# A change to a kernel

A Trainium2 kernel in raw Bass. Each change is traced through the code before it is run; then its result is given, and at the end why.

## The inputs

From the reference program:

~~~python
kernel_name = 'mk_recurrent_d1_jaxref_r8_b64d6f'
~~~

The reference program's inputs, by name, type and shape:

~~~text
L0_attn_hidden_states: float32 [4, 512, 256]
L0_attn_W_qkv: float32 [256, 8192]
L0_attn_W_z: float32 [256, 4096]
L0_attn_W_b: float32 [256, 32]
L0_attn_W_a: float32 [256, 32]
L0_attn_conv_w: float32 [8192, 4]
L0_attn_dt_bias: float32 [32]
L0_attn_A_log: float32 [32]
L0_attn_norm_w: float32 [128]
L0_attn_W_out: float32 [4096, 256]
L0_ffn_W_router: float32 [8, 256]
L0_ffn_W_sgate: float32 [1, 256]
L0_ffn_Ws_gate_up: float32 [256, 1408]
L0_ffn_Ws_down: float32 [704, 256]
L0_ffn_We_gate_up: float32 [8, 256, 352]
L0_ffn_We_down: float32 [8, 176, 256]
~~~

## The kernel

This version passes the check below. Parts that the changes do not touch are left out, as marked.

~~~python
from contextlib import ExitStack
import numpy as np
import concourse.bass as bass
from concourse import mybir
F32 = mybir.dt.float32
BF16 = mybir.dt.bfloat16
ALU = mybir.AluOpType
ACT = mybir.ActivationFunctionType
AX = mybir.AxisListType
P = 128
BASE = 1
BATCH, T, D = 4, 512, 256
KT = D // P
NV, NK, KC = 32, 16, 4
REP = NV // NK
C = 128
NC_ = T // C
TILES = BATCH * NC_
U = REP * NC_
STEPS = NK * BATCH
UNITS = STEPS * U
E, I_MOE, I_SH = 8, 176, 704
F = E * I_MOE + I_SH
FT = -(-F // P)
NSMALL = 2 * NV + E + 1
LN_EPS, L2_EPS, RMS_EPS = 1e-5, 1e-6, 1e-6
LOG_DECAY_MIN = -110.0
ROUND = 1.5 * 2.0 ** 23
MASKED = -30000.0
LEVELS = (2, 4, 8, 16, 32, 64)
NL = len(LEVELS)
BETA, GAM, NGAM, WSUF, GAMC = range(5)
KINDS = 5
def constants():
    r, c = np.arange(P)[:, None], np.arange(P)[None, :]
    def merge(s):
        return ((r // s) % 2 == 0) & (c // s == r // s + 1)
    parts = [r == c, r <= c, r > c, np.ones((P, P), bool), (c < r) * MASKED, merge(1) * -1.0]
    parts += [merge(s) for s in LEVELS]
    parts += [np.broadcast_to(np.arange(E) - E, (P, E))]
    return np.ascontiguousarray(np.concatenate([np.asarray(x, np.float32) for x in parts], 1))
IDENT, UPTO, AFTER, ONES, HIDE, MERGE1, MERGE2 = (P * k for k in range(7))
IOTA = MERGE2 + NL * P
NCONST = IOTA + E
def prepare_block(nc, x, small_w, decay_rows, keep, g_rows, comb_rows):
    cst, xnT, prep = keep["cst"], keep["xnT"], keep["prep"]
    with ExitStack() as ctx:
        def sb(name, shape, dt=F32):
            return ctx.enter_context(nc.sbuf_tensor(name, shape, dt))
        def sem(name):
            return ctx.enter_context(nc.semaphore(name))
# ... lines 52 to 85 left out
        ps_t = [ctx.enter_context(nc.psum_tensor(f"ps_t{k}", [P, 512], F32)) for k in range(2)]
        ps_s = [ctx.enter_context(nc.psum_tensor(f"ps_s{k}", [P, 512], F32)) for k in range(2)]
        ps_g = [ctx.enter_context(nc.psum_tensor(f"ps_g{k}", [P, 512], F32)) for k in range(4)]
# ... lines 89 to 118 left out
            def link(ins):
                chain[0] += 1
                ins.then_inc(vec, 1)
                dve.wait_ge(vec, chain[0])
# ... lines 123 to 179 left out
            def pick(hot, src):
                link(nc.vector.tensor_reduce(top[:, :], src[:, :, :], AX.X, ALU.max))
                topb = top[:, :].unsqueeze(2).to_broadcast([P, TILES, E])
                link(nc.vector.tensor_tensor(hit[:, :, :], src[:, :, :], topb, ALU.is_equal))
                link(nc.vector.tensor_tensor(hit[:, :, :], hit[:, :, :], iota, ALU.mult))
                link(nc.vector.tensor_reduce(top[:, :], hit[:, :, :], AX.X, ALU.min))
                link(nc.vector.tensor_tensor(hot[:, :, :], iota, topb, ALU.is_equal))
# ... lines 187 to 198 left out
        def _(pool):
            pool.wait_ge(var_ready, 1)
            nc.gpsimd.tensor_tensor(rstd[:, :], var[:, :], expo[:, :], ALU.pow).then_inc(pow_done, 1)
# ... lines 202 to 214 left out
            def units(ap):
                return ap.rearrange("p (s u) -> p s u", u=U)
# ... lines 217 to 274 left out
def ffn_block(nc, wg_dram, wu_dram, wd_dram, keep, comb_rows):
# ... lines 276 to 284 left out
    GROUPS = ((0, 1), (1, 4), (4, 9), (9, FT))
    comb_v = comb_rows.rearrange("(t e) c -> t e c", e=E + 1)
    with ExitStack() as ctx:
        def sb(name, shape, dt=F32):
            return ctx.enter_context(nc.sbuf_tensor(name, shape, dt))
        def sem(name):
            return ctx.enter_context(nc.semaphore(name))
# ... lines 292 to 297 left out
        ps_g = [ctx.enter_context(nc.psum_tensor(f"fps_g{k}", [P, 512], F32)) for k in range(2)]
        ps_u = [ctx.enter_context(nc.psum_tensor(f"fps_u{k}", [P, 512], F32)) for k in range(2)]
        ps_o = [ctx.enter_context(nc.psum_tensor(f"fps_o{k}", [P, 512], F32)) for k in range(2)]
        w_in, wd_in, scale_in = [sem(f"ffn_w_in{k}") for k in range(len(GROUPS))], sem("wd_in"), sem("scale_in")
        g_ps, u_ps, silu_done, prod_done, hid_done = sem("g_ps"), sem("u_ps"), sem("silu_done"), sem("prod_done"), sem("hid_done")
        o_ps, gate_done = sem("o_ps"), sem("gate_done")
        block = ctx.enter_context(nc.Block())
        @block.sync
        def _(sp):
            for k, (j0, j1) in enumerate(GROUPS):
                cols = slice(j0 * P, j1 * P)
                sp.dma_start(wg[:, :, cols], wg_dram[:, :, cols]).then_inc(w_in[k], 16)
                sp.dma_start(wu[:, :, cols], wu_dram[:, :, cols]).then_inc(w_in[k], 16)
            sp.dma_start(wd[:, :, :], wd_dram).then_inc(wd_in, 16)
        @block.gpsimd
        def _(pool):
            with pool.Fori(0, BATCH) as b:
                pool.wait_ge(hid_done, b * FT + BASE)
                for j, p0, p1, e in spans:
                    src = comb_v[bass.ds(b * NC_, NC_), e, :].unsqueeze(0).to_broadcast([p1 - p0, NC_, P])
                    nc.gpsimd.dma_start(scale[p0:p1, j, :].rearrange("p (c t) -> p c t", c=NC_), src).then_inc(scale_in, 16)
        @block.scalar
        def _(act):
            act.sem_inc(silu_done, BASE)
            act.sem_inc(gate_done, BASE)
            with act.Fori(0, BATCH) as b:
                for j in range(FT):
                    act.wait_ge(g_ps, b * FT + j + 1)
                    act.wait_ge(hid_done, b * FT + max(j - 1, 0) + BASE)
                    nc.scalar.activation(silu_g[:, j % 2, :], ps_g[j % 2][:, :], ACT.Silu).then_inc(silu_done, 1)
                for c in range(NC_):
                    act.wait_ge(o_ps, b * NC_ + c + 1 + BASE)
                    nc.scalar.activation(gate[:, bass.ds(b * NC_ + c, 1), :], ps_o[c % 2][:, 0:D],
                                         ACT.Silu).then_inc(gate_done, 1)
# ... lines 332 to 371 left out
def recurrent_block(nc, x, w_in_dram, w_z_dram, w_out_dram, norm_dram, keep, g_rows, out):
    cst, xnT, prep, gate = keep["cst"], keep["xnT"], keep["prep"], keep["gate"]
    with ExitStack() as ctx:
        def sb(name, shape, dt=F32):
            return ctx.enter_context(nc.sbuf_tensor(name, shape, dt))
        def sem(name):
            return ctx.enter_context(nc.semaphore(name))
# ... lines 379 to 397 left out
        conv = sb("conv", [P, 4, T])
# ... lines 399 to 407 left out
        kw = [sb(f"kw{k}", [P, U, P]) for k in range(2)]
        scores = [sb(f"scores{k}", [P, U, C]) for k in range(2)]
# ... lines 410 to 412 left out
        inv = [sb(f"inv{k}", [P, U, C]) for k in range(2)]
        invT = sb("invT", [P, U, C])
        wneg = sb("wneg", [P, U, C])
        state = sb("state", [P, REP * P])
        resid = sb("resid", [P, REP * P])
        from_state = sb("from_state", [P, REP * P])
        upd = sb("upd", [P, REP * P])
# ... lines 420 to 427 left out
        ps = [ctx.enter_context(nc.psum_tensor(f"rps{k}", [P, 512], F32)) for k in range(8)]
        PROJ_BANK = (4, 5, 6, 7)
        ORDER = (1, 2, 3, 0)
        rows_in, cols_in, win_in, wz_in, wout_in, norm_in = (sem(s) for s in ("rows_in", "cols_in", "win_in", "wz_in", "wout_in", "norm_in"))
        init, passed = sem("init"), sem("passed")
        dt_ps, proj_ps, q_ps, k_ps, v_ps, kk_ps, w_ps, x_ps = (
            sem(s) for s in ("dt_ps", "proj_ps", "q_ps", "k_ps", "v_ps", "kk_ps", "w_ps", "x_ps"))
        z_ps, ks_ps, qs_ps, u_ps, o_ps, gT_ps, out_ps = (
            sem(s) for s in ("z_ps", "ks_ps", "qs_ps", "u_ps", "o_ps", "gT_ps", "out_ps"))
        decay_done, conv0_done, mixed_done, ksq_done, qsq_done, v_done, w_done = (
            sem(s) for s in ("decay_done", "conv0_done", "mixed_done", "ksq_done", "qsq_done", "v_done", "w_done"))
        z_done, fs_done, upd_done, osq_done, gT_done, wout_done = (
            sem(s) for s in ("z_done", "fs_done", "upd_done", "osq_done", "gT_done", "wout_done"))
        tap_done, bm1_done, b_done, m_done, kw_done, inv1_done, inv_done = (
            sem(s) for s in ("tap_done", "bm1_done", "b_done", "m_done", "kw_done", "inv1_done", "inv_done"))
        r_done, st_done, o_done, gated_done, acc_done = (sem(s) for s in ("r_done", "st_done", "o_done", "gated_done", "acc_done"))
# ... lines 444 to 446 left out
        WX = 2 * NL
        INV = 4 * NL - 2
        BS = 2 * (NL - 1)
        x_back = [t[:, :, :].rearrange("p a n -> p (a n)")[:, 0:NC_ * D] for t in (decay, bm1, conv, mixed)]
        block = ctx.enter_context(nc.Block())
        def counts(i, b):
            return lambda k: i * (k * BATCH) + k * b + BASE
        @block.sync
        def _(sp):
# ... lines 456 to 459 left out
            with sp.Fori(0, NK) as i:
# ... lines 461 to 466 left out
                for b in range(BATCH):
# ... lines 468 to 476 left out
                    sp.sem_inc(passed, 1)
                    sp.wait_ge(st_done, st_used)
                    sp.sem_inc(passed, 1)
                    sp.wait_ge(fs_done, fs_used)
                    sp.sem_inc(passed, 1)
                    sp.dma_start(cols[b % 2][:, :], prep[:, bass.ds(step, 1), :]).then_inc(cols_in, 16)
                    if b == 0:
                        z_used, out_used = sp.snap(i * (2 * BATCH) + 2 + BASE), sp.snap(i + 1)
                        sp.wait_ge(z_ps, z_used)
                        sp.sem_inc(passed, 1)
                        sp.dma_start(w_z[:, :, :], w_z_dram[bass.ds(i, 1)].rearrange("o p k n -> (o p) k n")).then_inc(wz_in, 16)
# ... lines 488 to 499 left out
        def _(pe):
            ident = cst[:, IDENT:IDENT + P]
            def scan_parts(r, n):
                def read_state(c):
                    pe.wait_ge(st_done, n(5) + (2 * c - 1))
                    pe.wait_ge(upd_done, n(4) + c)
                    pe.wait_ge(o_done, n(4) + c)
                    cs = slice(c * C, (c + 1) * C)
                    nc.tensor.matmul(ps[6][:, 0:REP * P], qkT[r][:, 1, cs], state[:, :], start=True, stop=True).then_inc(ks_ps, 1)
                    nc.tensor.matmul(ps[7][:, 0:REP * P], qkT[r][:, 0, cs], state[:, :], start=True, stop=True).then_inc(qs_ps, 1)
                def solve(c):
                    if c:
                        pe.wait_ge(r_done, n(6) + 2 * c)
                    for g in range(REP):
                        rhs = resid[:, g * P:(g + 1) * P] if c else v[r][:, g * NC_, :]
                        last = nc.tensor.matmul(ps[6][:, g * P:(g + 1) * P], inv[r][:, g * NC_ + c, :], rhs,
                                                start=True, stop=True)
                    last.then_inc(u_ps, 1)
                def attend(c):
                    pe.wait_ge(upd_done, n(4) + c + 1)
                    if c:
                        pe.wait_ge(fs_done, n(6) + 2 * c)
                    for g in range(REP):
                        last = nc.tensor.matmul(ps[7][:, g * P:(g + 1) * P], scores[r][:, g * NC_ + c, :],
                                                upd[:, g * P:(g + 1) * P], start=True, stop=True)
                    if c < NC_ - 1:
                        for g in range(REP):
                            last = nc.tensor.matmul(ps[7][:, (REP + g) * P:(REP + g + 1) * P], kw[r][:, g * NC_ + c, :],
                                                    upd[:, g * P:(g + 1) * P], start=True, stop=True)
                    last.then_inc(o_ps, 1)
                return read_state, solve, attend
            def gated_transpose(n, g):
                pe.wait_ge(gated_done, n(8) + 8)
                pe.wait_ge(inv_done, n(INV) + INV)
                for c in range(NC_):
                    last = nc.tensor.transpose(ps[2 + g][:, c * C:(c + 1) * C], gated[:, c, g * P:(g + 1) * P], ident)
                last.then_inc(gT_ps, 1)
            def project_out(n, c, loads):
                if c == 0:
                    pe.wait_ge(gT_done, n(2) + 2)
                    pe.wait_ge(wout_done, loads)
                for g in range(REP):
                    last = nc.tensor.matmul(ps[2 + c // 2][:, (c % 2) * D:(c % 2 + 1) * D],
                                            gatedT[:, g, c * C:(c + 1) * C], w_outn[:, g, :],
                                            start=(g == 0), stop=(g == REP - 1))
                if c % 2:
                    last.then_inc(out_ps, 1)
            def project_z(tb, c):
                for m in range(KT):
                    last = nc.tensor.matmul(ps[4 + c // 2][:, (c % 2) * D:(c % 2 + 1) * D],
                                            xnT[:, m, tb * T + c * C:tb * T + (c + 1) * C], w_z[:, m, :],
                                            start=(m == 0), stop=(m == KT - 1))
                if c % 2:
                    last.then_inc(z_ps, 1)
            def merge_w(n, lv, g):
                if lv == 0:
                    pe.wait_ge(bs0_done, n(2))
                    pe.wait_ge(inv1_done, n(2))
                    pe.wait_ge(m_done, n(2))
                else:
                    pe.wait_ge(bs_done, n(BS) + 2 * (lv - 1) + g + 1)
                    pe.wait_ge(inv_done, n(INV) + 4 * (lv - 1) + 2 * g + 2)
                for c in range(NC_):
                    last = nc.tensor.matmul(ps[g][:, c * C:(c + 1) * C], bs[g][lv % 2][:, c, :],
                                            invT[:, g * NC_ + c, :], start=True, stop=True)
                last.then_inc(w_ps, 1)
            def merge_x(n, lv, g, r):
                pe.wait_ge(w_done, n(WX) + 2 * lv + g + 1)
                if lv == 0:
                    pe.wait_ge(x1_done, n(2))
                    pe.wait_ge(acc_done, n(2))
                for c in range(NC_):
                    u = g * NC_ + c
                    last = nc.tensor.matmul(ps[2 + g][:, c * C:(c + 1) * C], wneg[:, u, :], inv[r][:, u, :], start=True, stop=True)
                if lv == NL - 2:
                    for c in range(NC_):
                        u = g * NC_ + c
                        last = nc.tensor.matmul(ps[g][:, c * C:(c + 1) * C], inv[r][:, u, :], wneg[:, u, :], start=True, stop=True)
                last.then_inc(x_ps, 1)
            for s in (dt_ps, proj_ps, q_ps, k_ps, v_ps, kk_ps, w_ps, x_ps,
                      z_ps, ks_ps, qs_ps, u_ps, o_ps, gT_ps, out_ps):
                pe.sem_inc(s, BASE)
            pe.wait_ge(init, 5)
            with pe.Fori(0, NK) as i:
                for b in range(BATCH):
                    p, r = b % 2, 1 - b % 2
                    n = counts(i, b)
                    read_state, solve, attend = scan_parts(r, n)
                    def differences():
                        pe.wait_ge(rows_in, n(32) - BASE + 32)
                        pe.wait_ge(z_done, n(2))
                        for g in range(REP):
                            nc.tensor.matmul(ps[4 + g][:, :], identb[:, :], hide[:, :, :].rearrange("p c t -> p (c t)"),
                                             start=True, stop=False)
                            for c in range(NC_):
                                at = slice((g * NC_ + c) * C, (g * NC_ + c + 1) * C)
                                last = nc.tensor.matmul(ps[4 + g][:, c * C:(c + 1) * C], lrow[:, at], rrow[:, at],
                                                        start=False, stop=(c == NC_ - 1))
                            last.then_inc(dt_ps, 1)
                    def project(j):
                        if j < 2:
                            pe.wait_ge(decay_done, n(2) + j + 1)
                        else:
                            pe.wait_ge(upd_done, n(4))
                            pe.wait_ge(o_done, n(4))
                        if j == ORDER[0]:
                            pe.wait_ge(win_in, i * 16 + 16)
                        for m in range(KT):
                            last = nc.tensor.matmul(ps[PROJ_BANK[j]][:, :], w_in[:, m * 4 * P + j * P:m * 4 * P + (j + 1) * P],
                                                    xnT[:, m, b * T:(b + 1) * T], start=(m == 0), stop=(m == KT - 1))
                        last.then_inc(proj_ps, 1)
                    def by_token(j):
                        pe.wait_ge(mixed_done, n(4) + ORDER.index(j) + 1)
                        src = qkT[p][:, j, :] if j < 2 else mixed[:, j - 2, :]
                        for c in range(NC_):
                            last = nc.tensor.transpose(ps[PROJ_BANK[j]][:, c * C:(c + 1) * C], src[:, c * C:(c + 1) * C], ident)
                        last.then_inc((q_ps, k_ps, v_ps, v_ps)[j], 1)
                    def k_products(j):
                        pe.wait_ge(w_done, n(WX) + WX)
                        pe.wait_ge(mixed_done, n(4) + 4)
                        for c in range(NC_):
                            cs = slice(c * C, (c + 1) * C)
                            last = nc.tensor.matmul(ps[j][:, cs], qkT[p][:, 1, cs], qkT[p][:, 1 - j, cs], start=True, stop=True)
                        last.then_inc(kk_ps, 1)
                    differences()
                    for lv in range(NL):
                        merge_w(n, lv, 0)
                        merge_w(n, lv, 1)
                        if lv == 0:
                            project(1)
                        if lv == 2:
                            by_token(1)
                        if lv == 3:
                            by_token(2)
                        if lv == 4:
                            by_token(0)
                        merge_x(n, lv, 0, r)
                        merge_x(n, lv, 1, r)
                        if lv == 0:
                            project(2)
                        if lv == 1:
# ... lines 641 to 646 left out
                    k_products(1)
                    pe.wait_ge(inv_done, n(INV) + INV)
                    pe.wait_ge(v_done, n(2) + 2)
                    loads = i + (1 if b < 2 else 2)
# ... lines 651 to 655 left out
                    read_state(1)
                    pe.wait_ge(qsq_done, n(1) + 1)
                    pe.wait_ge(wz_in, (i + (1 if b == 0 else 2)) * 16)
                    project_z(tb, 0)
                    solve(1)
# ... lines 661 to 677 left out
            for lv in range(NL):
# ... lines 679 to 681 left out
                merge_x(n, lv, 1, 1)
            pe.wait_ge(inv_done, n(INV) + INV)
            pe.wait_ge(z_done, n(2))
            for g in range(REP):
# ... lines 686 to 704 left out
        def _(act):
            def col(r, kind, u):
                return cols[r][:, kind * U + u:kind * U + u + 1]
            def chunks(ap):
                return ap.rearrange("p (c t) -> p c t", c=NC_)
            def scan_parts(r, n):
                def take_updates(c):
                    act.wait_ge(u_ps, n(4) + c + 1)
                    act.wait_ge(o_ps, n(4) + c)
                    for g in range(REP):
                        last = nc.scalar.activation(upd[:, g * P:(g + 1) * P], ps[6][:, g * P:(g + 1) * P], ACT.Copy,
                                                    scale=beta_k2[r][:, g * NC_ + c:g * NC_ + c + 1])
                    last.then_inc(upd_done, 1)
                def take_state_part(c):
                    act.wait_ge(qs_ps, n(3) + c)
                    act.wait_ge(o_done, n(4) + c)
                    for g in range(REP):
                        nc.scalar.activation(from_state[:, g * P:(g + 1) * P], ps[7][:, g * P:(g + 1) * P], ACT.Copy,
                                             scale=col(r, GAM, g * NC_ + c)).then_inc(fs_done, 1)
                def squares(c):
                    act.wait_ge(o_done, n(4) + c + 1)
                    if c == 0:
                        act.wait_ge(o_pow, n(4))
                        act.wait_ge(gT_ps, n(2) + 2)
                    for g in range(REP):
                        u = g * NC_ + c
                        last = nc.scalar.activation(gated[:, c, g * P:(g + 1) * P], o[:, c, g * P:(g + 1) * P], ACT.Square,
                                                    accum_out=o_sq[:, u:u + 1])
                    last.then_inc(osq_done, 1)
                return take_updates, take_state_part, squares
            def take_transposes(n):
                act.wait_ge(out_ps, n(2))
                for g in range(REP):
                    act.wait_ge(gT_ps, n(2) + g + 1)
                    nc.scalar.activation(gatedT[:, g, :], ps[2 + g][:, :], ACT.Copy).then_inc(gT_done, 1)
            def gate_z(n, h):
                act.wait_ge(gated_done, n(8) + 8)
                act.wait_ge(z_ps, n(2) + h + 1)
                nc.scalar.activation(z[:, 2 * h:2 * h + 2, :], ps[4 + h][:, :].rearrange("p (c d) -> p c d", c=2),
                                     ACT.Silu).then_inc(z_done, 1)
            def take_w(n, lv, g):
                act.wait_ge(w_ps, n(WX) + 2 * lv + g + 1)
                act.wait_ge(x_ps, n(WX) + max(2 * lv + g - 1, 0))
                nc.scalar.activation(wneg[:, g * NC_:(g + 1) * NC_, :], chunks(ps[g][:, :]), ACT.Copy, scale=-1.0).then_inc(w_done, 1)
            def scale_out_weights(loads):
                act.wait_ge(wout_in, loads * 16)
                nc.scalar.activation(w_outn[:, :, :], w_out[:, :, :], ACT.Copy, scale=norm_w[:, 0:1]).then_inc(wout_done, 1)
# ... lines 752 to 757 left out
            with act.Fori(0, NK) as i:
                for b in range(BATCH):
                    p, r = b % 2, 1 - b % 2
                    n = counts(i, b)
                    take_updates, take_state_part, squares = scan_parts(r, n)
                    def first_tap(j):
                        act.wait_ge(proj_ps, n(4) + ORDER.index(j) + 1)
                        act.wait_ge(mixed_done, n(4))
                        nc.scalar.activation(conv[:, j, :], ps[PROJ_BANK[j]][:, :], ACT.Copy,
                                             scale=w_in[:, KT * 4 * P + j * KC + KC - 1:KT * 4 * P + (j + 1) * KC]).then_inc(conv0_done, 1)
                    def silu(j):
                        act.wait_ge(tap_done, n(12) + 3 * ORDER.index(j) + 3)
                        if j < 2:
                            act.wait_ge(qs_ps, n(3))
                            dst = qkT[p][:, j, :]
                        else:
                            act.wait_ge(v_ps, n(2))
                            dst = mixed[:, j - 2, :]
                        nc.scalar.activation(dst, conv[:, j, :], ACT.Silu).then_inc(mixed_done, 1)
                    def squares_by_token(j):
                        if j:
                            act.wait_ge(k_ps, n(1) + 1)
                            act.wait_ge(k_pow, n(4))
                        else:
                            act.wait_ge(q_ps, n(1) + 1)
                            act.wait_ge(q_pow, n(5))
                        act.wait_ge(o_ps, n(4))
                        sums, done = ((q_sq, qsq_done), (k_sq, ksq_done))[j]
                        for c in range(NC_):
                            last = nc.scalar.activation(kw[p][:, j * NC_ + c, :], ps[4 + j][:, c * C:(c + 1) * C], ACT.Square,
                                                        accum_out=sums[:, c:c + 1])
                        last.then_inc(done, 1)
                    def take_v(j):
                        act.wait_ge(v_ps, n(2) + j + 1)
                        act.wait_ge(k_pow, n(4) + 4)
                        for c in range(NC_):
                            last = nc.scalar.activation(v[p][:, j * NC_ + c, :], ps[6 + j][:, c * C:(c + 1) * C], ACT.Copy,
                                                        scale=k_norm[:, c:c + 1])
                        last.then_inc(v_done, 1)
# ... lines 797 to 799 left out
                    for g in range(REP):
                        act.wait_ge(dt_ps, n(2) + g + 1)
                        nc.scalar.activation(decay[:, g * NC_:(g + 1) * NC_, :], chunks(ps[4 + g][:, :]), ACT.Exp).then_inc(decay_done, 1)
                    if b == 2:
                        act.wait_ge(out_ps, n(2))
                        scale_out_weights(i + 2)
                    for lv in range(NL):
# ... lines 807 to 817 left out
                            first_tap(0)
                        if lv == 3:
                            silu(3)
                            silu(0)
                        if lv == 4:
                            take_v(0)
                            squares_by_token(0)
                    take_v(1)
                    take_updates(0)
                    take_transposes(n)
                    take_state_part(1)
                    take_updates(1)
                    gate_z(n, 0)
                    squares(0)
# ... lines 832 to 854 left out
        def _(dve):
            def col(r, kind, u):
                return cols[r][:, kind * U + u:kind * U + u + 1]
            def chunks(ap):
                return ap.rearrange("p (c t) -> p c t", c=NC_)
            def scan_parts(r, n):
                def residual(c):
                    dve.wait_ge(ks_ps, n(3) + c)
                    dve.wait_ge(u_ps, n(4) + c)
                    for g in range(REP):
                        u = g * NC_ + c
                        nc.vector.scalar_tensor_tensor(resid[:, g * P:(g + 1) * P], ps[6][:, g * P:(g + 1) * P],
                                                       col(r, NGAM, u), v[r][:, u, :], ALU.mult, ALU.add).then_inc(r_done, 1)
                def output(c):
                    dve.wait_ge(o_ps, n(4) + c + 1)
                    if c < NC_ - 1:
                        dve.wait_ge(st_done, n(5) + max(2 * c - 1, 0))
                        if c:
                            for g in range(REP):
                                part = slice(g * P, (g + 1) * P)
                                nc.vector.scalar_tensor_tensor(state[:, part], state[:, part], col(r, GAMC, g * NC_ + c),
                                                               ps[7][:, (REP + g) * P:(REP + g + 1) * P],
                                                               ALU.mult, ALU.add).then_inc(st_done, 1)
                        else:
                            nc.vector.tensor_copy(state[:, :], ps[7][:, REP * P:2 * REP * P]).then_inc(st_done, 1)
                    if c:
                        dve.wait_ge(fs_done, n(6) + 2 * c)
                        nc.vector.tensor_tensor(o[:, c, :], ps[7][:, 0:REP * P], from_state[:, :], ALU.add).then_inc(o_done, 1)
                    else:
                        dve.wait_ge(osq_done, n(4))
                        nc.vector.tensor_copy(o[:, c, :], ps[7][:, 0:REP * P]).then_inc(o_done, 1)
                return residual, output
            def gating(n, g):
                dve.wait_ge(o_pow, n(4))
                dve.wait_ge(o_done, n(4))
                dve.wait_ge(z_done, n(2))
                dve.wait_ge(gT_ps, n(2))
                for c in range(NC_):
                    u = g * NC_ + c
                    part = slice(g * P, (g + 1) * P)
                    nc.vector.scalar_tensor_tensor(gated[:, c, part], o[:, c, part], o_r[:, u:u + 1], z[:, c, part],
                                                   ALU.mult, ALU.mult).then_inc(gated_done, 1)
            def add_out(n, tb, h):
                dve.wait_ge(out_ps, n(2) + h + 1)
                at = slice(tb * NC_ + 2 * h, tb * NC_ + 2 * h + 2)
                nc.vector.tensor_tensor(acc[:, at, :], ps[2 + h][:, :].rearrange("p (c d) -> p c d", c=2),
                                        acc[:, at, :], ALU.add).then_inc(acc_done, 1)
            def update_inverse(n, lv, g, r):
                us = slice(g * NC_, (g + 1) * NC_)
                dve.wait_ge(x_ps, n(WX) + 2 * lv + g + 1)
                if lv:
                    dve.wait_ge(inv_done, n(INV) + 4 * (lv - 1) + 2 * g + 2)
                nc.vector.tensor_tensor(inv[r][:, us, :], chunks(ps[2 + g][:, :]), inv[r][:, us, :], ALU.add).then_inc(inv_done, 1)
                if lv < NL - 2:
                    dve.wait_ge(inv_done, n(INV) + 4 * lv + 2 * g + 1)
                    nc.vector.transpose(invT[:, us, :], inv[r][:, us, :]).then_inc(inv_done, 1)
                elif lv == NL - 2:
                    nc.vector.tensor_tensor(invT[:, us, :], chunks(ps[g][:, :]), invT[:, us, :], ALU.add).then_inc(inv_done, 1)
            for s in (tap_done, bm1_done, b_done, m_done, kw_done, inv1_done, inv_done,
                      r_done, st_done, o_done, gated_done, acc_done):
                dve.sem_inc(s, BASE)
            nc.vector.memset(lrow[:, :], 1.0)
            nc.vector.memset(rrow[:, :], 1.0).then_inc(init, 1)
            for t in (acc, qkT[1], v[1], kw[1], scores[1], inv[1], invT, bmat, o, z, bs[0][0], bs[0][1], bs[1][0], bs[1][1]):
# ... lines 919 to 931 left out
            with dve.Fori(0, NK) as i:
                for b in range(BATCH):
# ... lines 934 to 936 left out
                    def taps(j):
                        for t in range(KC - 1):
                            shift = KC - 1 - t
                            k = 4 * KT * P + j * KC + t
                            if t == 0:
                                dve.wait_ge(conv0_done, n(4) + ORDER.index(j) + 1)
                            else:
                                dve.wait_ge(tap_done, n(12) + 3 * ORDER.index(j) + t)
                            nc.vector.scalar_tensor_tensor(conv[:, j, shift:T], ps[PROJ_BANK[j]][:, 0:T - shift], w_in[:, k:k + 1],
                                                           conv[:, j, shift:T], ALU.mult, ALU.add).then_inc(tap_done, 1)
                    def b_of_head(g, part):
                        dst, scale, done = ((bm1, decay1, bm1_done), (bmat, decay, b_done))[part]
                        for c in range(NC_):
                            u = g * NC_ + c
                            nc.vector.scalar_tensor_tensor(dst[:, u, :], ps[0][:, c * C:(c + 1) * C], beta_k2[p][:, u:u + 1],
                                                           scale[:, u, :], ALU.mult, ALU.mult).then_inc(done, 1)
                    def scores_of_head(g):
                        us = slice(g * NC_, (g + 1) * NC_)
                        dve.wait_ge(kk_ps, n(2) + 2)
                        nc.vector.tensor_tensor(scores[p][:, us, :], chunks(ps[1][:, :]), decay[:, us, :], ALU.mult).then_inc(m_done, 1)
                    def decayed_k(g):
                        for c in range(NC_):
                            u = g * NC_ + c
                            nc.vector.tensor_scalar(kw[p][:, u, :], ps[5][:, c * C:(c + 1) * C], col(p, WSUF, u), None,
                                                    ALU.mult).then_inc(kw_done, 1)
                    def first_transpose(g):
                        us = slice(g * NC_, (g + 1) * NC_)
                        dve.wait_ge(x1_done, n(2) + g + 1)
                        nc.vector.transpose(invT[:, us, :], inv[p][:, us, :]).then_inc(inv1_done, 1)
                    for lv in range(NL):
                        update_inverse(n, lv, 0, r)
                        update_inverse(n, lv, 1, r)
                        if lv == 0:
                            taps(1)
                            gating(n, 0)
                        if lv == 1:
                            taps(2)
                            gating(n, 1)
                        if lv == 2:
                            taps(3)
                        if lv == 3:
                            taps(0)
                    dve.wait_ge(cols_in, n(16) - BASE + 16)
                    dve.wait_ge(ksq_done, n(1) + 1)
                    dve.wait_ge(qsq_done, n(1) + 1)
                    decayed_k(0)
                    decayed_k(1)
                    output(0)
                    dve.wait_ge(kk_ps, n(2) + 1)
                    dve.wait_ge(decay_done, n(2) + 2)
                    dve.wait_ge(d1_done, n(2) + 2)
                    dve.wait_ge(k_pow, n(4) + 4)
# ... lines 989 to 1003 left out
                    output(3)
                    dve.wait_ge(w_ps, n(WX) + WX)
                    first_transpose(0)
                    first_transpose(1)
# ... lines 1008 to 1032 left out
            for b in range(BATCH):
                row = acc[:, b * NC_:(b + 1) * NC_, :].rearrange("p c d -> p (c d)")
                nc.vector.tensor_tensor(row, row, x_back[b], ALU.add).then_inc(final, 1)
        @block.gpsimd
        def _(pool):
            def output_norms(n, r):
                pool.wait_ge(osq_done, n(4) + 4)
                pool.wait_ge(gated_done, n(8) + 8)
                nc.gpsimd.tensor_tensor(o_t[:, :], o_sq[:, :], q_mean2[r][:, :], ALU.mult).then_inc(o_pow, 1)
                pool.wait_ge(o_pow, n(4) + 1)
                nc.gpsimd.tensor_tensor(o_t[:, :], o_t[:, :], eps8[:, :], ALU.add).then_inc(o_pow, 1)
                pool.wait_ge(o_pow, n(4) + 2)
                nc.gpsimd.tensor_tensor(o_n[:, :], o_t[:, :], mhalf8[:, :], ALU.pow).then_inc(o_pow, 1)
                pool.wait_ge(o_pow, n(4) + 3)
                nc.gpsimd.tensor_tensor(o_r[:, :], o_n[:, :], q_scale[r][:, :], ALU.mult).then_inc(o_pow, 1)
            def masked(dst, src, g, at):
                mask = cst[:, at:at + P].unsqueeze(1).to_broadcast([P, NC_, P])
                return nc.gpsimd.tensor_tensor(dst, src[:, g * NC_:(g + 1) * NC_, :], mask, ALU.mult)
            def mask_level(n, lv, g):
                pool.wait_ge(w_ps, n(WX) + (2 * (lv - 2) + g + 1 if lv > 1 else 0))
                masked(bs[g][lv % 2][:, :, :], bmat, g, MERGE2 + lv * P).then_inc(bs_done, 1)
# ... lines 1054 to 1060 left out
                    def two_heads(small):
                        return small[:, :].unsqueeze(1).to_broadcast([P, REP, NC_])
                    def by_head(row):
                        return row.rearrange("p (g c) -> p g c", g=REP)
                    def k_norms():
                        pool.wait_ge(ksq_done, n(1) + 1)
                        pool.wait_ge(v_done, n(2))
                        pool.wait_ge(upd_done, n(4))
                        pool.wait_ge(cols_in, n(16) - BASE + 16)
                        nc.gpsimd.tensor_tensor(k_t[:, :], k_sq[:, :], eps8[:, 0:NC_], ALU.add).then_inc(k_pow, 1)
                        pool.wait_ge(k_pow, n(4) + 1)
                        nc.gpsimd.tensor_tensor(k_norm[:, :], k_t[:, :], half4[:, :], ALU.pow).then_inc(k_pow, 1)
                        nc.gpsimd.tensor_tensor(k_inv2[:, :], k_t[:, :], mone4[:, :], ALU.pow).then_inc(k_pow, 1)
                        pool.wait_ge(k_pow, n(4) + 3)
                        nc.gpsimd.tensor_tensor(by_head(beta_k2[p][:, :]), by_head(cols[p][:, BETA * U:(BETA + 1) * U]),
                                                two_heads(k_inv2), ALU.mult).then_inc(k_pow, 1)
                    def q_norms():
                        pool.wait_ge(qsq_done, n(1) + 1)
                        nc.gpsimd.tensor_tensor(q_t[:, :], q_sq[:, :], eps8[:, 0:NC_], ALU.add).then_inc(q_pow, 1)
                        pool.wait_ge(q_pow, n(5) + 1)
                        nc.gpsimd.tensor_tensor(q_rinv[:, :], q_t[:, :], mhalf8[:, 0:NC_], ALU.pow).then_inc(q_pow, 1)
                        pool.wait_ge(q_pow, n(5) + 2)
                        nc.gpsimd.tensor_tensor(by_head(q_scale[p][:, :]), two_heads(q_rinv), by_head(scale8[:, :]),
                                                ALU.mult).then_inc(q_pow, 1)
                        nc.gpsimd.tensor_tensor(q_t[:, :], q_rinv[:, :], q_rinv[:, :], ALU.mult).then_inc(q_pow, 1)
                        pool.wait_ge(q_pow, n(5) + 4)
                        nc.gpsimd.tensor_tensor(by_head(q_mean2[p][:, :]), two_heads(q_t), by_head(inv128[:, :]),
                                                ALU.mult).then_inc(q_pow, 1)
# ... lines 1089 to 1116 left out
_INS = ["x", "small_w", "decay_rows", "consts", "ffn_gate", "ffn_up", "ffn_down", "w_in", "w_z", "w_out", "norm_w"]
def program(nc, a, out):
    with ExitStack() as ctx:
        def sb(name, shape):
            return ctx.enter_context(nc.sbuf_tensor(name, shape, F32))
# ... lines 1122 to 1128 left out
        g_rows = nc.dram_tensor("g_rows", [4, UNITS * C], F32).ap()
        comb_rows = nc.dram_tensor("comb_rows", [TILES * (E + 1), P], F32).ap()
# ... lines 1131 to 1133 left out
def kernel(**inputs):
# ... lines 1135 to 1137 left out
    def rows(w):
        return w.reshape(KT, P, -1).transpose(1, 0, 2)
    def padded(w):
        return np.concatenate([w, np.zeros((FT * P - F,) + w.shape[1:], w.dtype)])
    def by_unit(row):
        return np.broadcast_to(row.reshape(NK, 1, REP, 1), (NK, BATCH, REP, NC_)).reshape(UNITS)
# ... lines 1144 to 1151 left out
    def up_or_gate(k):
        return padded(np.concatenate([gu_e[:, :, k * I_MOE:(k + 1) * I_MOE].transpose(0, 2, 1).reshape(E * I_MOE, D),
                                      gu_s[:, k * I_SH:(k + 1) * I_SH].T])).T
# ... lines 1155 to 1170 left out
    for name in _INS:
        arr = np.ascontiguousarray(data[name])
        arrays[f"in_{name}"] = arr
        aps[name] = nc.dram_tensor(f"in_{name}", arr.shape, mybir.dt.from_np(arr.dtype), kind="ExternalInput").ap()
    out = nc.dram_tensor("out", [BATCH, T, D], F32, kind="ExternalOutput").ap()
# ... lines 1176 to 1179 left out
~~~

## The check

Each version is built for the chip and then run in the instruction-level simulator with its race detector on. The run must end, and the outputs must be finite and agree with the reference within bounds. A version can fail by a data race, a semaphore race, a deadlock, NaN or inf, wrong values, a read of memory that it has not written, or a refusal by the build. The simulator fills memory that was never written with NaN and refuses most reads of bytes that still belong to an earlier tile.

## Change 1, to the kernel above

~~~diff
--- before.py
+++ after.py
@@ -432,8 +432,8 @@
         init, passed = sem("init"), sem("passed")
         dt_ps, proj_ps, q_ps, k_ps, v_ps, kk_ps, w_ps, x_ps = (
             sem(s) for s in ("dt_ps", "proj_ps", "q_ps", "k_ps", "v_ps", "kk_ps", "w_ps", "x_ps"))
-        z_ps, ks_ps, qs_ps, u_ps, o_ps, gT_ps, out_ps = (
-            sem(s) for s in ("z_ps", "ks_ps", "qs_ps", "u_ps", "o_ps", "gT_ps", "out_ps"))
+        y_ps, z_ps, ks_ps, qs_ps, u_ps, s_ps, o_ps, gT_ps, out_ps = (
+            sem(s) for s in ("y_ps", "z_ps", "ks_ps", "qs_ps", "u_ps", "s_ps", "o_ps", "gT_ps", "out_ps"))
         decay_done, conv0_done, mixed_done, ksq_done, qsq_done, v_done, w_done = (
             sem(s) for s in ("decay_done", "conv0_done", "mixed_done", "ksq_done", "qsq_done", "v_done", "w_done"))
         z_done, fs_done, upd_done, osq_done, gT_done, wout_done = (
@@ -503,9 +503,9 @@
                 def read_state(c):
                     pe.wait_ge(st_done, n(5) + (2 * c - 1))
                     pe.wait_ge(upd_done, n(4) + c)
-                    pe.wait_ge(o_done, n(4) + c)
                     cs = slice(c * C, (c + 1) * C)
                     nc.tensor.matmul(ps[6][:, 0:REP * P], qkT[r][:, 1, cs], state[:, :], start=True, stop=True).then_inc(ks_ps, 1)
+                    pe.wait_ge(o_done, n(4) + c)
                     nc.tensor.matmul(ps[7][:, 0:REP * P], qkT[r][:, 0, cs], state[:, :], start=True, stop=True).then_inc(qs_ps, 1)
                 def solve(c):
                     if c:
@@ -519,13 +519,14 @@
                     pe.wait_ge(upd_done, n(4) + c + 1)
                     if c:
                         pe.wait_ge(fs_done, n(6) + 2 * c)
-                    for g in range(REP):
-                        last = nc.tensor.matmul(ps[7][:, g * P:(g + 1) * P], scores[r][:, g * NC_ + c, :],
-                                                upd[:, g * P:(g + 1) * P], start=True, stop=True)
                     if c < NC_ - 1:
                         for g in range(REP):
                             last = nc.tensor.matmul(ps[7][:, (REP + g) * P:(REP + g + 1) * P], kw[r][:, g * NC_ + c, :],
                                                     upd[:, g * P:(g + 1) * P], start=True, stop=True)
+                        last.then_inc(s_ps, 1)
+                    for g in range(REP):
+                        last = nc.tensor.matmul(ps[7][:, g * P:(g + 1) * P], scores[r][:, g * NC_ + c, :],
+                                                upd[:, g * P:(g + 1) * P], start=True, stop=True)
                     last.then_inc(o_ps, 1)
                 return read_state, solve, attend
             def gated_transpose(n, g):
@@ -558,7 +559,7 @@
                     pe.wait_ge(m_done, n(2))
                 else:
                     pe.wait_ge(bs_done, n(BS) + 2 * (lv - 1) + g + 1)
-                    pe.wait_ge(inv_done, n(INV) + 4 * (lv - 1) + 2 * g + 2)
+                    pe.wait_ge(inv_done, n(INV) + 4 * (lv - 1) + 2 * g + (2 if lv < NL - 1 else 1))
                 for c in range(NC_):
                     last = nc.tensor.matmul(ps[g][:, c * C:(c + 1) * C], bs[g][lv % 2][:, c, :],
                                             invT[:, g * NC_ + c, :], start=True, stop=True)
@@ -568,16 +569,19 @@
                 if lv == 0:
                     pe.wait_ge(x1_done, n(2))
                     pe.wait_ge(acc_done, n(2))
-                for c in range(NC_):
-                    u = g * NC_ + c
-                    last = nc.tensor.matmul(ps[2 + g][:, c * C:(c + 1) * C], wneg[:, u, :], inv[r][:, u, :], start=True, stop=True)
+                if lv == NL - 1:
+                    pe.wait_ge(inv_done, n(INV) + 4 * (lv - 1) + 2 * g + 2)
                 if lv == NL - 2:
                     for c in range(NC_):
                         u = g * NC_ + c
                         last = nc.tensor.matmul(ps[g][:, c * C:(c + 1) * C], inv[r][:, u, :], wneg[:, u, :], start=True, stop=True)
+                    last.then_inc(y_ps, 1)
+                for c in range(NC_):
+                    u = g * NC_ + c
+                    last = nc.tensor.matmul(ps[2 + g][:, c * C:(c + 1) * C], wneg[:, u, :], inv[r][:, u, :], start=True, stop=True)
                 last.then_inc(x_ps, 1)
             for s in (dt_ps, proj_ps, q_ps, k_ps, v_ps, kk_ps, w_ps, x_ps,
-                      z_ps, ks_ps, qs_ps, u_ps, o_ps, gT_ps, out_ps):
+                      y_ps, z_ps, ks_ps, qs_ps, u_ps, s_ps, o_ps, gT_ps, out_ps):
                 pe.sem_inc(s, BASE)
             pe.wait_ge(init, 5)
             with pe.Fori(0, NK) as i:
@@ -631,7 +635,7 @@
                             by_token(1)
                         if lv == 3:
                             by_token(2)
-                        if lv == 4:
+                        if lv == 5:
                             by_token(0)
                         merge_x(n, lv, 0, r)
                         merge_x(n, lv, 1, r)
@@ -763,6 +767,8 @@
                     def first_tap(j):
                         act.wait_ge(proj_ps, n(4) + ORDER.index(j) + 1)
                         act.wait_ge(mixed_done, n(4))
+                        act.wait_ge(ksq_done, n(1))
+                        act.wait_ge(qsq_done, n(1))
                         nc.scalar.activation(conv[:, j, :], ps[PROJ_BANK[j]][:, :], ACT.Copy,
                                              scale=w_in[:, KT * 4 * P + j * KC + KC - 1:KT * 4 * P + (j + 1) * KC]).then_inc(conv0_done, 1)
                     def silu(j):
@@ -781,10 +787,9 @@
                         else:
                             act.wait_ge(q_ps, n(1) + 1)
                             act.wait_ge(q_pow, n(5))
-                        act.wait_ge(o_ps, n(4))
                         sums, done = ((q_sq, qsq_done), (k_sq, ksq_done))[j]
                         for c in range(NC_):
-                            last = nc.scalar.activation(kw[p][:, j * NC_ + c, :], ps[4 + j][:, c * C:(c + 1) * C], ACT.Square,
+                            last = nc.scalar.activation(conv[:, j, c * C:(c + 1) * C], ps[4 + j][:, c * C:(c + 1) * C], ACT.Square,
                                                         accum_out=sums[:, c:c + 1])
                         last.then_inc(done, 1)
                     def take_v(j):
@@ -821,8 +826,8 @@
                             silu(0)
                         if lv == 4:
                             take_v(0)
-                            squares_by_token(0)
-                    take_v(1)
+                            take_v(1)
+                    squares_by_token(0)
                     take_updates(0)
                     take_transposes(n)
                     take_state_part(1)
@@ -866,8 +871,8 @@
                         nc.vector.scalar_tensor_tensor(resid[:, g * P:(g + 1) * P], ps[6][:, g * P:(g + 1) * P],
                                                        col(r, NGAM, u), v[r][:, u, :], ALU.mult, ALU.add).then_inc(r_done, 1)
                 def output(c):
-                    dve.wait_ge(o_ps, n(4) + c + 1)
                     if c < NC_ - 1:
+                        dve.wait_ge(s_ps, n(3) + c + 1)
                         dve.wait_ge(st_done, n(5) + max(2 * c - 1, 0))
                         if c:
                             for g in range(REP):
@@ -877,6 +882,7 @@
                                                                ALU.mult, ALU.add).then_inc(st_done, 1)
                         else:
                             nc.vector.tensor_copy(state[:, :], ps[7][:, REP * P:2 * REP * P]).then_inc(st_done, 1)
+                    dve.wait_ge(o_ps, n(4) + c + 1)
                     if c:
                         dve.wait_ge(fs_done, n(6) + 2 * c)
                         nc.vector.tensor_tensor(o[:, c, :], ps[7][:, 0:REP * P], from_state[:, :], ALU.add).then_inc(o_done, 1)
@@ -901,15 +907,16 @@
                                         acc[:, at, :], ALU.add).then_inc(acc_done, 1)
             def update_inverse(n, lv, g, r):
                 us = slice(g * NC_, (g + 1) * NC_)
-                dve.wait_ge(x_ps, n(WX) + 2 * lv + g + 1)
                 if lv:
                     dve.wait_ge(inv_done, n(INV) + 4 * (lv - 1) + 2 * g + 2)
+                if lv == NL - 2:
+                    dve.wait_ge(y_ps, n(2) + g + 1)
+                    nc.vector.tensor_tensor(invT[:, us, :], chunks(ps[g][:, :]), invT[:, us, :], ALU.add).then_inc(inv_done, 1)
+                dve.wait_ge(x_ps, n(WX) + 2 * lv + g + 1)
                 nc.vector.tensor_tensor(inv[r][:, us, :], chunks(ps[2 + g][:, :]), inv[r][:, us, :], ALU.add).then_inc(inv_done, 1)
                 if lv < NL - 2:
                     dve.wait_ge(inv_done, n(INV) + 4 * lv + 2 * g + 1)
                     nc.vector.transpose(invT[:, us, :], inv[r][:, us, :]).then_inc(inv_done, 1)
-                elif lv == NL - 2:
-                    nc.vector.tensor_tensor(invT[:, us, :], chunks(ps[g][:, :]), invT[:, us, :], ALU.add).then_inc(inv_done, 1)
             for s in (tap_done, bm1_done, b_done, m_done, kw_done, inv1_done, inv_done,
                       r_done, st_done, o_done, gated_done, acc_done):
                 dve.sem_inc(s, BASE)
@@ -967,19 +974,19 @@
                         update_inverse(n, lv, 0, r)
                         update_inverse(n, lv, 1, r)
                         if lv == 0:
+                            gating(n, 0)
                             taps(1)
-                            gating(n, 0)
                         if lv == 1:
                             taps(2)
-                            gating(n, 1)
                         if lv == 2:
                             taps(3)
                         if lv == 3:
                             taps(0)
-                    dve.wait_ge(cols_in, n(16) - BASE + 16)
-                    dve.wait_ge(ksq_done, n(1) + 1)
-                    dve.wait_ge(qsq_done, n(1) + 1)
-                    decayed_k(0)
+                        if lv == 4:
+                            gating(n, 1)
+                            dve.wait_ge(cols_in, n(16) - BASE + 16)
+                            dve.wait_ge(ksq_done, n(1) + 1)
+                            decayed_k(0)
                     decayed_k(1)
                     output(0)
                     dve.wait_ge(kk_ps, n(2) + 1)
~~~

### Trace

1. Hunks in order.
 - New semaphores y_ps and s_ps.
 - `read_state`: the o_done wait moves behind the ps[6] matmul.
 - `attend`: the kw matmuls into ps[7] columns 256..511 come first and raise s_ps; the scores matmuls into columns 0..255 follow and raise o_ps.
 - `merge_w`: the last level waits for one inv_done less.
 - `merge_x`: a new inv_done wait at level 5; at level 4 the ps[g] product goes first and raises y_ps.
 - Both new semaphores get the BASE increment.
 - `by_token(0)` moves from level 4 to level 5.
 - `first_tap` gains ksq_done and qsq_done waits.
 - `squares_by_token` writes conv instead of kw and loses its o_ps wait.
 - ACT: take_v(1) moves into level 4, squares_by_token(0) behind the loop.
 - DVE `output`: the state update waits for s_ps; the o_ps wait moves behind it.
 - `update_inverse`: at level 4 invT is updated first, on y_ps.
 - DVE loop: gating(0), gating(1) and decayed_k(0) move; a qsq_done wait goes.

2. Semaphore counts. s_ps rises for c = 0, 1, 2, three per step. The wait is `n(3) + c + 1`; at i=0, b=0 that is 2, 3, 4 over BASE 1, and at i=0, b=1 it is 5, 6, 7. y_ps rises twice per step, at level 4 for g = 0, 1; `n(2) + g + 1` gives 2 and 3 in the first step. Both are raised by PE alone. The counts agree.

3. `read_state(c)`. Does the ps[6] write need o_done? Before it, ps[6] was read by `take_updates(c-1)`, which `upd_done, n(4) + c` covers. `residual(c-1)` read it before r_done, and solve(c-1) waited on r_done ahead of that update. state[:, :] is complete by `st_done, n(5) + (2 * c - 1)`: for c=1, one copy; for c=2, three; for c=3, five. The ps[7] write still sits behind o_done. This hunk is ordered.

4. Level 4 and 5 of the inverse. By then inv_done has 16 increments in the step (four levels of four). Level 4 now gives: 17 invT g=0, 18 inv g=0, 19 invT g=1, 20 inv g=1. merge_w(5, g) waits for 16 + 2g + 1, that is 17 and 19: invT ready and ps[g] read out. merge_x(5, g) waits for 18 and 20, so inv is written and ps[2+g] is read out. DVE at level 5 also waits for 18 and 20 and raises 21 and 22, equal to INV = 22.

5. Is there an overlap in those banks? After y_ps for g=0, DVE reads ps[0] while PE writes ps[2], then ps[1] and ps[3]. merge_w(5,0) writes ps[0] only after 17. The banks are separate. invT was last read by merge_w(4, g), ahead of y_ps on PE, whose matmuls complete in program order. wneg is rewritten by take_w(5, g) after x_ps reaches 2*5+g-1 = 9 or 10, that is, after merge_x(4, g). This holds.

6. conv as scratch. conv[:, j] is last read by silu(j) on ACT, and by_token(j) waits for that mixed_done before q_ps or k_ps is raised. The next step's first_tap waits for `ksq_done, n(1)` and `qsq_done, n(1)`, covering the previous writes. The final load of x_back into conv lies in omitted lines, so its wait cannot be read.

7. kw without the o_ps wait. kw[p] was read by the previous step's attend(0..2). DVE's own output(3) of that step waited for all four o_ps before decayed_k runs. decayed_k reads ps[5] after ksq_done, after ACT's reads of ps[5]. The qsq_done wait formerly kept ACT's squares(0) out of kw, and those now go to conv, so the removal is harmless.

8. Moved work on ACT, PE and DVE. by_token(0) at level 5 writes ps[4] after four mixed_done; squares_by_token(0) follows the loop and needs q_ps, which PE raises before merge_x(5). PE asks for qsq_done only before project_z(0), and solve(0) does not appear to need it in the printed lines. gating(1) at level 4 waits on previous-step counts only; gated_transpose waits for `gated_done, n(8) + 8` and for all inv_done. decayed_k(0) at level 4 needs squares_by_token(1), whose place on ACT is omitted. No cycle shows in the printed lines.

9. Now `attend` against `output`. PE issues for c = 0, 1, 2:
`ps[7][:, (REP + g) * P:(REP + g + 1) * P]` for g = 0, 1 (columns 256..511), then `last.then_inc(s_ps, 1)`, then `ps[7][:, g * P:(g + 1) * P]` for g = 0, 1 (columns 0..255), then o_ps. DVE now does
`dve.wait_ge(s_ps, n(3) + c + 1)` and reads ps[7] columns 256..511, by tensor_copy at c=0 and by scalar_tensor_tensor at c=1, 2. Only after that does it wait for o_ps.
Is anything holding the scores matmuls until that read ends? Before them PE waits only for upd_done and, if c, fs_done, both ahead of the kw matmuls. Between the s_ps increment and the scores matmuls there is no wait. The DVE side waits for s_ps and for an older st_done; neither implies the scores matmuls are done.

10. The bytes are disjoint (1024 bytes each), so is this harmless? ps[7] is `[P, 512]` F32, exactly one 2 KiB bank, and both accesses cover all 128 partitions. The Trainium skill's PSUM page says a TensorE write and a VectorE read in one bank and quadrant at the same time raise PSUM_COLLISION, disjoint columns included, and that ordering has to be by bank. The hardware does not arbitrate. The old code avoided this because DVE's single o_ps wait came after all matmuls of attend.

11. Does the overlap happen at run time? At c=0 of the first step, s_ps reaches 2 when the second kw matmul completes. The scores matmuls are already queued on PE, 128 columns each, and write ps[7] right then, while DVE wakes and reads a 256-column slice. The same recurs at c=1 and c=2 of every step. The pair is unordered on any schedule, and likely to overlap.

12. The rest of `output`: st_done now may precede o_done, so read_state(c+1) writes ps[6] while DVE reads ps[7]; different banks. o is copied after o_ps, as before.

13. Weighing: counts, inverse reordering, conv scratch and kw reuse close. The one fault is the DVE read of ps[7]'s upper half against PE's writes to its lower half, a bank conflict between two engines with no ordering, met at the first output(0). Values would stay right if only bytes were compared, which leaves some chance of a pass. The forecast is a race reported on that PSUM bank.

Verdict before the run: it fails with a data race (chance of passing: 17 in 100).

### Result

The version failed with a data race.

~~~text
PsumBankConflict: PSUM bank conflict (core 0): DVE READ(rps7) and the earlier PE WRITE(rps7) both use PSUM bank 7, partitions 0-31, and nothing orders them: the earlier instruction is PE instruction #778 and engine DVE is only synchronized with PE instructions through #776.
Prior Instruction I-1753 :  PE Matmult out=[dt.float32@rps7_set+128:[[512, 128], [1, 128]]] in=[dt.float32@upd_set+128:[[256, 128], [1, 128]], dt.float32@scores1_set+512:[[1024, 128], [1, 128]]] start_tensor_calc=True stop_tensor_calc=True tile_size=(128, 128) tile_position=(0, 0)  update:S[o_ps]++1
Current Instruction I-4471 : DVE TensorCopy wait:S[st_done]>=R[DVE_tmp_4468] out=[dt.float32@state_set:[[256, 128], [1, 256]]] in=[dt.float32@rps7_set+256:[[512, 128], [1, 256]]]  update:S[st_done]++1
  Fil
~~~

## Trying a fix

Steps 9 to 11 found it: the earlier PE #778, I-1753, is a scores matmul of `attend(0)` raising o_ps; I-4471 is DVE's first state copy, synchronized only through kw matmul #776. Moving the kw products to ps[6], free after upd_done, keeps the early state update.

~~~diff
--- before.py
+++ after.py
@@ -522,5 +522,5 @@
                     if c < NC_ - 1:
                         for g in range(REP):
-                            last = nc.tensor.matmul(ps[7][:, (REP + g) * P:(REP + g + 1) * P], kw[r][:, g * NC_ + c, :],
+                            last = nc.tensor.matmul(ps[6][:, (REP + g) * P:(REP + g + 1) * P], kw[r][:, g * NC_ + c, :],
                                                     upd[:, g * P:(g + 1) * P], start=True, stop=True)
                         last.then_inc(s_ps, 1)
@@ -879,8 +879,8 @@
                                 part = slice(g * P, (g + 1) * P)
                                 nc.vector.scalar_tensor_tensor(state[:, part], state[:, part], col(r, GAMC, g * NC_ + c),
-                                                               ps[7][:, (REP + g) * P:(REP + g + 1) * P],
+                                                               ps[6][:, (REP + g) * P:(REP + g + 1) * P],
                                                                ALU.mult, ALU.add).then_inc(st_done, 1)
                         else:
-                            nc.vector.tensor_copy(state[:, :], ps[7][:, REP * P:2 * REP * P]).then_inc(st_done, 1)
+                            nc.vector.tensor_copy(state[:, :], ps[6][:, REP * P:2 * REP * P]).then_inc(st_done, 1)
                     dve.wait_ge(o_ps, n(4) + c + 1)
                     if c:
~~~

The kw writes follow `take_updates(c)` by upd_done, DVE reads ps[6] after s_ps, and `read_state(c + 1)` rewrites that bank only after st_done counts 1, 3 or 5 state updates. Scores keep ps[7], which DVE reads after o_ps. No count or allocation changes. Left-out uses of ps[6], or the final load into conv against the moved squares, could still race; passing is likely. Chance of passing: 85 in 100.

The patched version passed the check.

The pass confirms that the bank conflict on ps[7] is gone and that the left-out lines raise no fault in the check; the patched version was not run on a chip. The patch cures the fault by parting the banks and adds no wait: `read_state` already waited for st_done before writing ps[6]. It gives up nothing printed. Moving the o_ps wait back ahead of the state read would also order the pair (not run), but loses the early state update.

## Why change 1 failed

The Trainium skill's PSUM page decides the case: two engines must be ordered by bank and quadrant, disjoint columns included. In the passing kernel `dve.wait_ge(o_ps, n(4) + c + 1)` stood ahead of the state read and followed every matmul of `attend`. On a chip the overlap raises PSUM_COLLISION and can corrupt the read (not run).

The trace in hindsight. Steps 9 and 10 decided it. Step 7 holds: each pass reads kw[r] in `attend` and writes kw[p], and p and r swap from pass to pass, so kw[p] was last read by the attend calls of the pass before, and output(3) of that pass waited on DVE for its fourth o_ps before this pass's decayed_k. Step 8 rested on the left-out place of squares_by_token(1), and step 6 left the x_back load open; the patched version passed with both unchanged. Step 12 words as new what was so before: the old `output` also raised st_done ahead of o_done. New is that `read_state` no longer waits for o_done before it writes ps[6]; its conclusion stands. The failing result settles step 13's doubt: the check does not take disjoint columns of one bank as harmless.

To carry over. When a PSUM read is released by an earlier semaphore than before, check which later matmuls, of any group, may write that bank with nothing ordering them against the read; disjoint columns of one bank and quadrant do not separate two engines.
